# A change to a kernel

A Trainium2 kernel in raw Bass. Each change is traced through the code before it is run; then its result is given, and at the end why.

## The inputs

From the reference program:

~~~python
kernel_name = 'mk_macaron_d2_jaxref_r8_0ed636'
~~~

The reference program's inputs, by name, type and shape:

~~~text
L0_attn_x: float32 [1, 2048, 128]
L0_attn_A_log: float32 [128, 16]
L0_attn_W_B: float32 [16, 128]
L0_attn_W_C: float32 [128, 16]
L0_attn_D_skip: float32 [128]
L0_attn_log_dt: float32 [128]
L0_attn_W_in: float32 [256, 128]
L0_attn_b_in: float32 [256]
L0_attn_W_out: float32 [128, 128]
L0_attn_b_out: float32 [128]
L0_attn_ln_g: float32 [128]
L0_attn_ln_b: float32 [128]
L0_ffn_router_w: float32 [128, 8]
L0_ffn_router_b: float32 [8]
L0_ffn_expert_w: float32 [8, 128, 128]
L0_ffn_expert_b: float32 [8, 128]
L1_attn_Wq: float32 [128, 128]
L1_attn_Wk: float32 [128, 128]
L1_attn_Wv: float32 [128, 128]
L1_attn_Wo: float32 [128, 128]
L1_ffn_w1_w: float32 [512, 128]
L1_ffn_w1_s: float32 [512]
L1_ffn_w2_w: float32 [512, 128]
L1_ffn_w2_s: float32 [512]
L1_ffn_h1_w: float32 [512, 512]
L1_ffn_h1_s: float32 [512]
L1_ffn_h2_w: float32 [512, 512]
L1_ffn_h2_s: float32 [512]
L1_ffn_w3_w: float32 [128, 512]
L1_ffn_w3_s: float32 [128]
~~~

## The kernel

This version passes the check below. Parts that the changes do not touch are left out, as marked.

~~~python
import math
from contextlib import ExitStack
import numpy as np
import concourse.bass as bass
from concourse import mybir
F32 = mybir.dt.float32
F32R = mybir.dt.float32r
BF16 = mybir.dt.bfloat16
I32 = mybir.dt.int32
ALU = mybir.AluOpType
ACT = mybir.ActivationFunctionType
AX = mybir.AxisListType
P = 128
T = 2048
D = 128
NT = T // P
CH = 512
NC = T // CH
TPC = CH // P
E = 8
S = 16
HID = 512
HB = HID // P
NH = 16
DK = D // NH
G = 4
EPS = 1e-5
NEG = -1e30
SCALE = 1.0 / math.sqrt(DK)
LAG = 6
PARTS = 3
PAIRS = [(a, b) for a in range(PARTS) for b in range(PARTS)]
KR = len(PAIRS) * DK
MR = 2
COL = {}
# ... lines 36 to 38 left out
NCOL = sum(n for _, n in COL.values())
ROW = {}
for _name, _n in (("router_b", E), ("expert_b", E * D), ("b_out", D), ("log_dt", D), ("A_log", S * D)):
    ROW[_name] = (sum(n for _, n in ROW.values()), _n)
NROW = sum(n for _, n in ROW.values())
BIAS_ROWS = (0, 64, 96)
class Mark:
    def __init__(self, owner):
        self.owner, self.used, self.value = owner, False, None
class Dmas:
    def __init__(self, sem):
        self.sem, self.n = sem, 0
        self.mark = Mark(self)
class Banks:
    def __init__(self, ids, readers, state):
        self.ids, self.readers, self.state = ids, readers, state
    def take(self):
        free = [b for b in self.ids if b not in self.state["busy"]]
        b = min(free, key=lambda b: self.state["given"].get(b, -1))
        self.state["busy"].add(b)
        return b, list(self.readers[b])
    def give(self, b, *marks):
        self.state["busy"].discard(b)
        self.state["turn"] += 1
        self.state["given"][b] = self.state["turn"]
        self.readers[b] = list(marks)
def wave(gens, lag):
    gens, turn = list(gens), 0
    live = set(range(len(gens)))
    while live:
        for g in sorted(live):
            if turn >= g * lag and next(gens[g], "end") == "end":
                live.discard(g)
        turn += 1
def in_turn(*steps):
    for one in steps:
        yield from one
def build(nc, dram, out):
    ctx = ExitStack()
    with ctx:
        queues = {n: [] for n in ("tensor", "vector", "scalar", "gpsimd", "sync")}
        sems = {n: ctx.enter_context(nc.semaphore(f"done_{n}")) for n in ("tensor", "vector", "scalar", "gpsimd")}
        def put(engine, instruction, after=(), arms=False):
            m = Mark(engine)
            for a in after:
                a.used = True
            queues[engine].append((instruction, list(after), m, "arms" if arms else None))
            return m
        def dmas(name):
            return Dmas(ctx.enter_context(nc.semaphore(name)))
        def dma(group, dst, src, after=(), engine="sync"):
            for a in after:
                a.used = True
            group.n += 1
            queues[engine].append((lambda e: e.dma_start(dst, src), list(after), None, group))
        PE = lambda f, after=(): put("tensor", f, after)
        DVE = lambda f, after=(): put("vector", f, after)
        SC = lambda f, after=(): put("scalar", f, after)
        GP = lambda f, after=(): put("gpsimd", f, after)
        top = [nc.sbuf_base]
        def sb(name, shape, dt=F32):
            size = int(np.prod(shape[1:])) * mybir.dt.size(dt)
            t = nc.alloc_sbuf_tensor_at(name, shape, dt, offset=(top[0] + 31) // 32 * 32)
            top[0] = (top[0] + 31) // 32 * 32 + size
            return t
        psum = ctx.enter_context(nc.psum_tensor("psum", [P, 8, CH], F32))
        readers = {b: [] for b in range(8)}
        bank_state = {"busy": set(), "given": {}, "turn": 0}
        X = sb("X", [P, NT, D])
        XT = sb("XT", [P, NC, CH])
        xn = sb("xn", [P, NC, TPC, D])
        stats = sb("stats", [P, NT, 6])
        meanvar = sb("meanvar", [P, NT, 2])
        vareps = sb("vareps", [P, NT])
# ... lines 113 to 123 left out
        FW = {"w1": (0, HID), "w2": (HID, HID), "h1": (2 * HID, HB * HID), "h2": (2 * HID + HB * HID, HB * HID),
              "w3": (2 * HID + 2 * HB * HID, HB * D)}
        NFW = 2 * HID + 2 * HB * HID + HB * D
        NFC = NFW // CH
# ... lines 128 to 141 left out
        lg = sb("lg", [P, NC, TPC, E])
        mx = sb("mx", [P, NC, TPC])
        ex = sb("ex", [P, NC, TPC, E])
        den = sb("den", [P, NC, TPC])
        hot = sb("hot", [P, NC, TPC, E])
        gates = sb("gates", [P, NC, TPC, E])
        half = sb("half", [P, NC, 2, D])
        winT = sb("winT", [P, 2 * D])
        woutT = sb("woutT", [P, D])
        wbT = sb("wbT", [P, S])
        wcT = sb("wcT", [S, D])
        meanw = sb("meanw", [P, P])
        dtc = sb("dtc", [P, 3])
# ... lines 155 to 163 left out
        XP = sb("XP", [P, T])
        ZS = sb("ZS", [P, T])
        th = sb("th", [P, NC, CH])
        Bt = sb("Bt", [P, S, NT])
        U = sb("U", [P, S * NT])
        H = sb("H", [P, S * NT])
        Ysb = sb("Ysb", [P, NT, S])
        xmT = sb("xmT", [S, T])
        YT = sb("YT", [P, NC, CH])
# ... lines 173 to 175 left out
        QS, PR = 4, 8
# ... lines 177 to 184 left out
        rope = sb("rope", [P, 2, 2, CH])
# ... lines 186 to 206 left out
        def col(name, n=0):
            return cols[:, COL[name][0] + n:COL[name][0] + n + 1]
        def row(name):
            return rows[:, ROW[name][0]:ROW[name][0] + ROW[name][1]]
# ... lines 211 to 223 left out
        ld_idx = dmas("ld_idx")
# ... lines 225 to 235 left out
        dma(ld_att, wo[:], dram["WoT"])
        dma(ld_att, identb[:], dram["identb"])
        dma(ld_att, mask_qk[:], dram["mask_qk"])
        dma(ld_att, mask_kq[:], dram["mask_kq"])
        fw_in = dmas("fw_in")
        ld_mlp = dmas("ld_mlp")
        dma(ld_mlp, fraw[:], dram["mlp_w"])
        c_half = GP(lambda e: e.memset(neghalf[:], -0.5))
        dma(ld_idx, partsel[:], dram["partsel"], engine="scalar")
        c_mean = GP(lambda e: e.memset(meanw[:], 1.0 / D))
        c_krow = GP(lambda e: e.memset(krow[:], 0.0))
        xw = [[x_in[c].mark] for c in range(NC)]
        xn_readers = [[] for _ in range(NC)]
        xt_readers = [[] for _ in range(NC)]
        def norm(src, writers, c):
            j0 = TPC * c
            for t in range(TPC):
                m = DVE(lambda e, t=t: e.bn_stats(stats[:, j0 + t, :], src(t)), writers if t == 0 else ())
            yield
            for t in range(TPC):
                m = DVE(lambda e, t=t: e.bn_aggr(meanvar[:, j0 + t, :], stats[:, j0 + t, :]), [m] if t == 0 else ())
            ve = GP(lambda e: e.tensor_scalar(vareps[:, j0:j0 + TPC], meanvar[:, j0:j0 + TPC, 1], EPS, None, ALU.add), [m])
            r = GP(lambda e: e.tensor_tensor(rstd[:, j0:j0 + TPC], vareps[:, j0:j0 + TPC], neghalf[:], ALU.pow), [ve, c_half])
            yield
            yield
            for t in range(TPC):
                m = DVE(lambda e, t=t: e.tensor_scalar(xn[:, c, t, :], src(t), meanvar[:, j0 + t, 0:1],
                                                       rstd[:, j0 + t:j0 + t + 1], ALU.subtract, ALU.mult),
                        ([r] + xn_readers[c]) if t == 0 else ())
            yield
            return m
        def turn(c, m, banks):
            b, free = banks.take()
            for t in range(TPC):
                p = PE(lambda e, t=t: e.transpose(psum[:, b, P * t:P * (t + 1)], xn[:, c, t, :], ident[:]),
                       ([m, ld_first.mark] + free) if t == 0 else ())
            xn_readers[c] = [p]
            return b, p
        allb = Banks(list(range(8)), readers, bank_state)
        def split_bias():
            lo, n = ROW["expert_b"][0], E * D + D
            m = SC(lambda e: e.activation(ebparts[:], rows[:, lo:lo + n], ACT.Copy), [ld_rows.mark])
            for r0 in BIAS_ROWS[1:]:
                m = DVE(lambda e, r0=r0: e.tensor_tensor(rows[r0:P, lo:lo + n], rows[r0:P, lo:lo + n], ebparts[r0:P, :], ALU.subtract), [m])
                m = SC(lambda e, r0=r0: e.activation(ebparts[r0:P, :], rows[r0:P, lo:lo + n], ACT.Copy), [m])
            return m
        def check_mlp_weights():
            rounded = SC(lambda e: e.activation(fw[:], fraw[:], ACT.Copy), [ld_mlp.mark])
            red = [[], []]
            for n in range(NFC):
                i, w = n % 2, slice(CH * n, CH * (n + 1))
                m = GP(lambda e, i=i, w=w: e.tensor_tensor(lowdiff[:, i, :], fraw[:, w], fw[:, w].bitcast(F32), ALU.subtract),
                       [rounded] + red[i])
                m = DVE(lambda e, i=i, n=n: e.tensor_reduce(lowmax[:, n:n + 1], lowdiff[:, i, :], AX.X, ALU.max, apply_absolute_value=True), [m])
                red[i] = [m]
                yield
            dma(fw_in, fw[:].bitcast(F32), fraw[:], red[0] + red[1])
            yield
            m = DVE(lambda e: e.tensor_reduce(lowtop[:], lowmax[:], AX.X, ALU.max), [m])
            m = GP(lambda e: e.partition_all_reduce(lowall[:], lowtop[:], P, bass.bass_isa.ReduceOp.max), [m])
            yield
            flagged[0] = DVE(lambda e: e.tensor_scalar(flag[:], lowall[:], 0.0, None, ALU.is_gt), [m])
        def ssm_params(g):
            lo, hi = math.log(1e-8), float(np.log(np.float32(1.0 - 1e-8)))
            r1 = SC(lambda e: e.activation(rowsA[:].rearrange("p s d -> p (s d)"), row("A_log"), ACT.Exp), [ld_rows.mark])
            rd = SC(lambda e: e.activation(row("log_dt"), row("log_dt"), ACT.Exp))
            rd = DVE(lambda e: e.tensor_scalar(row("log_dt"), row("log_dt"), 1e-4, 1.0, ALU.max, ALU.min), [rd])
            yield
            a = SC(lambda e: e.activation(dtc[:, 0:1], col("log_dt"), ACT.Exp), [ld_cols.mark])
            m = SC(lambda e: e.activation(loga[:], cols[:, COL["A_log"][0]:COL["A_log"][0] + S], ACT.Exp))
            yield
            a = DVE(lambda e: e.tensor_scalar(dtc[:, 1:2], dtc[:, 0:1], 1e-4, 1.0, ALU.max, ALU.min), [a])
            r1 = DVE(lambda e: e.scalar_tensor_tensor(rowsA[:], rowsA[:], -1.0, row("log_dt").unsqueeze(1).broadcast_to((P, S, D)),
                                                      ALU.mult, ALU.mult), [r1, rd])
            yield
            m = DVE(lambda e: e.tensor_scalar(loga[:], loga[:], dtc[:, 1:2], -1.0, ALU.mult, ALU.mult), [m, a])
            r1 = DVE(lambda e: e.tensor_scalar(rowsA[:], rowsA[:], lo, hi, ALU.max, ALU.min), [r1])
            yield
            m = DVE(lambda e: e.tensor_scalar(loga[:], loga[:], lo, hi, ALU.max, ALU.min), [m])
            b, free = allb.take()
            p = PE(lambda e, b=b: e.matmul(psum[:, b, 0:1], meanw[:], dtc[:, 1:2], start=True, stop=True), [a, c_mean] + free)
            g["dtm"] = SC(lambda e, b=b: e.activation(dtc[:, 2:3], psum[:, b, 0:1], ACT.Copy), [p])
            allb.give(b, g["dtm"])
            for s in range(S):
                pw = SC(lambda e, s=s: e.activation(powers[:, s, :], steps[:], ACT.Exp, scale=loga[:, s:s + 1]),
                        [m, ld_idx.mark])
                if s % 2:
                    yield
            g["decay"] = SC(lambda e: e.activation(decay[:], rowsA[:], ACT.Exp, scale=back[:, 0:1]), [r1])
            yield
            for q in range(S * P // CH):
                b, free = allb.take()
                p = PE(lambda e, q=q, b=b: e.matmul(psum[0:1, b, :], meanw[:, 0:1], powers[:, 4 * q:4 * q + 4, 1:P + 1],
                                                    start=True, stop=True), [pw] + free)
                m = SC(lambda e, q=q, b=b: e.activation(krow[:, 4 * q:4 * q + 4, 0:P],
                                                        psum[0:1, b, :].rearrange("p (s t) -> p s t", s=4), ACT.Copy), [p, c_krow])
                allb.give(b, m)
                yield
            scratch = nc.dram_tensor("kernel_rows", [S, 2 * P], F32, kind="Internal").ap()
            k_out, k_in = dmas("k_out"), dmas("k_in")
            dma(k_out, scratch.rearrange("s t -> (s t)").unsqueeze(0), krow[:].rearrange("p s t -> p (s t)"), [m])
            skew = bass.AP(tensor=scratch.tensor, offset=scratch.offset, ap=[[1, P], [2 * P, S], [1, P]])
            dma(k_in, toep[:], skew, [k_out.mark])
            g["toep"] = k_in.mark
            m = GP(lambda e: e.tensor_copy(carry[:], powers[:, :, 0:1].broadcast_to((P, S, NT))), [pw])
            g["carry"] = GP(lambda e: e.memset(carry[:, :, 0:1], 0.0), [m])
            yield
        def moe(c, ebias):
# ... lines 344 to 364 left out
            yield
            m = DVE(lambda e: e.scalar_tensor_tensor(hot[:, c, :, :], lg[:, c, :, :], 0.0, revidx[:], ALU.is_ge, ALU.mult), [m, ld_idx.mark])
            yield
            m = DVE(lambda e: e.tensor_reduce(mx[:, c, :], hot[:, c, :, :], AX.X, ALU.max), [m])
            d = DVE(lambda e: e.tensor_reduce(den[:, c, :], ex[:, c, :, :], AX.X, ALU.add), [x])
            yield
            m = DVE(lambda e: e.tensor_tensor(hot[:, c, :, :], hot[:, c, :, :], mx[:, c, :].unsqueeze(2).broadcast_to(full), ALU.is_equal), [m])
            d = DVE(lambda e: e.reciprocal(den[:, c, :], den[:, c, :]), [d])
            yield
            gated = DVE(lambda e: e.scalar_tensor_tensor(gates[:, c, :, :], hot[:, c, :, :], 0.5, den[:, c, :].unsqueeze(2).broadcast_to(full),
                                                         ALU.mult, ALU.mult), [d, m])
            done = []
            for t in range(TPC):
                j = TPC * c + t
                bs, last = [], []
                for h in range(2):
                    b, free = allb.take()
                    PE(lambda e, b=b, h=h: e.matmul(psum[:, b, :], partsel[:], ebparts[:, CH * h:CH * (h + 1)], start=True, stop=False),
                       free + [ebias, ld_idx.mark])
                    p = PE(lambda e, b=b, h=h, t=t: e.matmul(psum[:, b, :], XT[:, c, P * t:P * (t + 1)], mw[:, CH * h:CH * (h + 1)],
                                                             start=False, stop=True))
                    bs.append(b)
                    last.append(p)
                acc = [X[:, j, :], half[:, c, t % 2, :]]
                prev = [gated, None]
                for k in range(4):
                    for h in range(2):
                        e_id = 4 * h + k
                        src = psum[:, bs[h], P * k:P * (k + 1)]
                        gate = gates[:, c, t, e_id:e_id + 1]
                        w = ([last[h]] if k == 0 else []) + ([prev[h]] if prev[h] else [])
                        if h == 1 and k == 0:
                            w += half_readers.get((c, t % 2), [])
                            prev[h] = DVE(lambda e, a=acc[h], src=src, gate=gate: e.tensor_scalar(a, src, gate, None, ALU.mult), w)
                        else:
                            prev[h] = DVE(lambda e, a=acc[h], src=src, gate=gate:
                                          e.scalar_tensor_tensor(a, src, gate, a, ALU.mult, ALU.add), w)
                    if k < 3:
                        yield
                for h in range(2):
                    allb.give(bs[h], prev[h])
                m = GP(lambda e, a=acc: e.tensor_tensor(a[0], a[0], a[1], ALU.add), prev)
                half_readers[(c, t % 2)] = [m]
                done.append(m)
                yield
            xt_readers[c] = [last[1]]
            xw[c] = [done[-1]]
        half_readers = {}
        ssm_state = {}
        def ssm_front(c):
            tok = slice(CH * c, CH * (c + 1))
            m = yield from norm(lambda t: X[:, TPC * c + t, :], xw[c], c)
            xw[c] = [GP(lambda e: e.tensor_tensor(X[:, TPC * c:TPC * (c + 1), :], X[:, TPC * c:TPC * (c + 1), :],
                                                  xn[:, c, :, :], ALU.add), [m])]
            xn_readers[c] = list(xw[c]) + [m]
            m = yield from norm(lambda t: xn[:, c, t, :], [m], c)
            b, p = turn(c, m, allb)
            yield
            xt = SC(lambda e, b=b: e.activation(XT[:, c, :], psum[:, b, :], ACT.Identity, bias=col("ln_b"), scale=col("ln_g")),
                    [p, ld_cols.mark] + xt_readers[c])
            allb.give(b, xt)
            yield
            b, free = allb.take()
            p = PE(lambda e, b=b: e.matmul(psum[:, b, :], winT[:, 0:D], XT[:, c, :], start=True, stop=True),
                   [xt, ld_ssm.mark] + free)
            xp = SC(lambda e, b=b: e.activation(XP[:, tok], psum[:, b, :], ACT.Identity, bias=col("b_x")), [p])
            allb.give(b, xp)
            b, free = allb.take()
            p = PE(lambda e, b=b: e.matmul(psum[:, b, :], winT[:, D:2 * D], XT[:, c, :], start=True, stop=True), free)
            xt_readers[c] = [p]
            yield
            z = DVE(lambda e, b=b: e.tensor_scalar(ZS[:, tok], psum[:, b, :], col("b_z"), None, ALU.add), [p])
            allb.give(b, z)
            tz = SC(lambda e: e.activation(th[:, c, :], ZS[:, tok], ACT.Tanh, scale=0.5), [z])
            b, free = allb.take()
            for t in range(TPC):
                j = TPC * c + t
                pb = PE(lambda e, j=j, t=t, b=b: e.matmul(psum[:, b, S * t:S * (t + 1)], XP[:, P * j:P * (j + 1)], wbT[:], start=True, stop=True),
                        ([xp] + free) if t == 0 else ())
            yield
            bt = DVE(lambda e, b=b: e.tensor_scalar(Bt[:, :, TPC * c:TPC * (c + 1)].rearrange("p s j -> p j s"),
                                                    psum[:, b, 0:S * TPC].rearrange("p (j s) -> p j s", s=S), dtc[:, 2:3], None, ALU.mult),
                     [pb, params["dtm"]])
            allb.give(b, bt)
            zs = DVE(lambda e: e.scalar_tensor_tensor(ZS[:, tok], th[:, c, :], 1.0, ZS[:, tok], ALU.add, ALU.mult), [tz])
            ssm_state[c] = (xp, zs, bt)
            yield
        def ssm_conv(g):
            m = ssm_state[NC - 1][2]
            b, free = allb.take()
            for s in range(S):
                p = PE(lambda e, s=s, b=b: e.matmul(psum[:, b, NT * s:NT * (s + 1)], decay[:, s, :], Bt[:, s, :], start=True, stop=True),
                       ([m, g["decay"]] + free) if s == 0 else ())
            u = SC(lambda e, b=b: e.activation(U[:], psum[:, b, 0:S * NT], ACT.Copy, scale=1.0 / D), [p])
            allb.give(b, u)
            h = DVE(lambda e: e.tensor_tensor_scan(H[:], carry[:].rearrange("p s j -> p (s j)"), U[:], 0.0, ALU.mult, ALU.add), [u, g["carry"]])
            b, free = allb.take()
            for s in range(S):
                PE(lambda e, s=s, b=b: e.matmul(psum[:, b, NT * s:NT * (s + 1)], toep[:, s, :], Bt[:, s, :], start=True, stop=False),
                   [g["toep"]] + free)
                p = PE(lambda e, s=s, b=b: e.matmul(psum[:, b, NT * s + 1:NT * (s + 1)], powers[:, s, 0:P], H[:, NT * s:NT * (s + 1) - 1],
                                                    start=False, stop=True), [h])
            y = SC(lambda e, b=b: e.activation(Ysb[:].rearrange("p j s -> p s j"), psum[:, b, 0:S * NT].rearrange("p (s j) -> p s j", s=S), ACT.Copy), [p])
            allb.give(b, y)
            ssm_state["y"] = y
        def ssm_tail(c, ebias):
            tok = slice(CH * c, CH * (c + 1))
            xp, zs, _ = ssm_state[c]
            b, free = allb.take()
            for t in range(TPC):
                p = PE(lambda e, t=t, b=b: e.matmul(psum[0:S, b, P * t:P * (t + 1)], Ysb[:, TPC * c + t, :], mirror[:], start=True, stop=True),
                       ([ssm_state["y"]] + free) if t == 0 else ())
            xm = SC(lambda e, b=b: e.activation(xmT[:, tok], psum[0:S, b, :], ACT.Copy), [p])
            allb.give(b, xm)
            yield
            b, free = allb.take()
            p = PE(lambda e, b=b: e.matmul(psum[:, b, :], wcT[:], xmT[:, tok], start=True, stop=True), [xm] + free)
            yield
            y1 = DVE(lambda e, b=b: e.scalar_tensor_tensor(YT[:, c, :], XP[:, tok], col("D_skip"), psum[:, b, :], ALU.mult, ALU.add), [p, xp])
            allb.give(b, y1)
            yield
            y2 = DVE(lambda e: e.scalar_tensor_tensor(YT[:, c, :], YT[:, c, :], 0.5, ZS[:, tok], ALU.mult, ALU.mult), [y1, zs])
            b, free = allb.take()
            for t in range(TPC):
                PE(lambda e, t=t, b=b: e.matmul(psum[:, b, P * t:P * (t + 1)], partsel[:], ebparts[:, E * D:E * D + D], start=True, stop=False),
                   ([y2, ebias] + free) if t == 0 else ())
                p = PE(lambda e, t=t, b=b: e.matmul(psum[:, b, P * t:P * (t + 1)], YT[:, c, P * t:P * (t + 1)], woutT[:], start=False, stop=True))
            yield
            m = DVE(lambda e, b=b: e.tensor_tensor(X[:, TPC * c:TPC * (c + 1), :], psum[:, b, :].rearrange("p (t d) -> p t d", t=TPC),
                                                   X[:, TPC * c:TPC * (c + 1), :], ALU.add), [p] + xw[c])
            allb.give(b, m)
            xw[c] = [m]
            yield
        def W(name, kb, ob):
            width = D if name == "w3" else HID
            lo = FW[name][0] + kb * width + ob * P
            return slice(lo, lo + P)
        mlp_readers = {k: [] for k in [(n, i) for n in ("in", "hid0", "hid1", "th") for i in range(2)] + [("g", i) for i in range(4)]}
        mlp_count = [0]
        def products(jobs, after):
            def arms(e, last):
                def all_jobs(dt):
                    for b, high, low, weights in jobs:
                        n = len(weights)
                        for i, (act, w) in enumerate([(x, k) for k in range(n) for x in (high[k], low[k])]):
                            act, wt = (act, fw[:, weights[w]]) if dt is None else (act.bitcast(dt), fw[:, weights[w]].bitcast(dt))
                            m = e.matmul(psum[:, b, :], wt, act, start=i == 0, stop=i == 2 * n - 1)
                    last(m)
                with e.If_eq(low_flag[0], zero[0]):
                    all_jobs(None)
                with e.Else():
                    all_jobs(F32)
            return put("tensor", arms, after, arms=True)
        def mlp(c, ring, enter, late, store=None):
            q = c % 2
            def keep(dst, ob, value, m, engine):
                hi = SC(lambda e: e.activation(hidH[:, dst, q, ob, :], value, ACT.Copy), [m] + late + (mlp_readers[(f"hid{dst}", q)] if ob == 0 else []))
                return put(engine, lambda e: e.tensor_tensor(hidL[:, dst, q, ob, :], value, hidH[:, dst, q, ob, :].bitcast(F32), ALU.subtract), [hi])
# ... lines 523 to 582 left out
        MLP_IN = 5
        def mlps(gens, beside, per_step):
            def steps(c, n):
                for _ in range(n):
                    next(gens[c], None)
                    if c >= NC - 2:
                        for _ in range(per_step):
                            next(beside, None)
            def pair(cs, stages):
                for n in stages:
                    for c in cs:
                        steps(c, n)
# ... lines 595 to 604 left out
        def attention(enter, late):
            sbanks = Banks([0, 1, 2], readers, bank_state)
            pvb = 3
            mbanks = Banks([4, 5, 6], readers, bank_state)
            side = Banks([7], readers, bank_state)
            ones_v = GP(lambda e: e.memset(vaug[:], 1.0), enter)
            k_ones = {c: dmas(f"k_ones{c}") for c in range(NC)}
            ld_rope = {c: dmas(f"rope{c}") for c in range(NC)}
            k_in = {c: dmas(f"k_rows{c}") for c in range(NC)}
            q_in = {s: dmas(f"q_rows{s}") for s in range(NC * G)}
# ... lines 615 to 617 left out
            part_rows = nc.dram_tensor("part_rows", [NC, 2, PARTS, P, CH], BF16, kind="Internal").ap()
            rope_r, kp_r, qp_r, rt_r = [[], []], [], [], []
            slot_r = {}
            v_done = {}
            b4 = DVE(lambda e: e.memset(psum[:, pvb, :], 0.0), readers[pvb])
            readers[pvb] = [b4]
            def prepare(c, work):
                i = c % 2
                free_keys = enter if c < NC // 2 else late
                dma(k_ones[c], ks[c][KR:KR + MR, :, :].rearrange("p h t -> p (h t)"), dram["ones"].broadcast_to((MR, NH * CH)), free_keys)
                for k in range(2):
                    dma(ld_rope[c], rope[:, i, k, :], dram["rope"][k, :, CH * c:CH * (c + 1)], enter + rope_r[i])
                m = yield from norm(lambda t: X[:, TPC * c + t, :], xw[c], c)
                b, p = turn(c, m, work)
                xt = SC(lambda e, b=b: e.activation(XT[:, c, :], psum[:, b, :], ACT.Copy), [p] + xt_readers[c])
                work.give(b, xt)
                yield
                for what in range(2):
                    parts = [qparts[:, n, :] if what == 0 else kparts[:, n, :] for n in range(PARTS)]
                    old = qp_r if what == 0 else kp_r
                    m = []
                    for k in range(2):
                        b, free = work.take()
                        p = PE(lambda e, b=b, k=k, what=what: e.matmul(psum[:, b, :], wide[:, 2 * what + k, :], XT[:, c, :], start=True, stop=True),
                               [xt, ld_att.mark] + free)
                        m.append(DVE(lambda e, b=b, k=k: e.tensor_tensor(rt[:, k, :], psum[:, b, :], rope[:, i, k, :], ALU.mult),
                                     [p, ld_rope[c].mark] + enter + rt_r))
                        work.give(b, m[-1])
                    if what == 1:
                        rope_r[i] = [m[-1]]
                    yield
                    m = GP(lambda e: e.tensor_tensor(rt[:, 0, :], rt[:, 0, :], rt[:, 1, :], ALU.add), m)
                    m = SC(lambda e, parts=parts: e.activation(parts[0], rt[:, 0, :], ACT.Copy), [m] + old)
                    m = GP(lambda e, parts=parts: e.tensor_tensor(rt[:, 0, :], rt[:, 0, :], parts[0], ALU.subtract), [m])
                    yield
                    m = SC(lambda e, parts=parts: e.activation(parts[1], rt[:, 0, :], ACT.Copy), [m])
                    m = GP(lambda e, parts=parts: e.tensor_tensor(parts[2], rt[:, 0, :], parts[1], ALU.subtract), [m])
                    rt_r[:] = [m]
                    if what == 1:
                        dma(k_out[c], part_rows[c, 1].rearrange("n p t -> p n t"), kparts[:], [m])
                        for r, (_, n) in enumerate(PAIRS):
                            dma(k_in[c], ks[c][DK * r:DK * (r + 1), :, :],
                                part_rows[c, 1, n].rearrange("(h d) t -> d h t", d=DK), [k_out[c].mark])
                        kp_r[:] = [k_out[c].mark]
                    else:
                        dma(q_out[c], part_rows[c, 0].rearrange("n p t -> p n t"), qparts[:], [m])
                        qp_r[:] = [q_out[c].mark]
                    yield
                b, free = work.take()
                for t in range(TPC):
                    p = PE(lambda e, b=b, t=t: e.matmul(psum[:, b, P * t:P * (t + 1)], XT[:, c, P * t:P * (t + 1)], wide[:, 4, :], start=True, stop=True),
                           free if t == 0 else ())
                xt_readers[c] = [p]
                v = SC(lambda e, b=b: e.activation(vaug[:, TPC * c:TPC * (c + 1), :, 0:DK],
                                                   psum[:, b, :].rearrange("p (t h d) -> p t h d", t=TPC, h=NH), ACT.Copy), [p, ones_v])
                work.give(b, v)
                v_done[c] = v
                yield
            def load_q(s):
                c, g = divmod(s, NH // G)
                for r, (n, _) in enumerate(PAIRS):
                    dma(q_in[s], qs[s % QS][DK * r:DK * (r + 1), :, :],
                        part_rows[c, 0, n, G * DK * g:G * DK * (g + 1)].rearrange("(h d) t -> d h t", d=DK),
                        [q_out[c].mark] + (enter if s % QS < QS // 2 else late) + slot_r.get(s % QS, []))
            mcount = [0]
            def max_units(s):
                c, g = divmod(s, NH // G)
                i = s % 2
                for hh in range(G):
                    h = G * g + hh
                    for t in range(TPC):
                        keys = P * (TPC * c + t + 1)
                        for k in range(c + 1):
                            n = min(CH, keys - CH * k)
                            diag = k == c
                            b, free = mbanks.take()
                            p = PE(lambda e, b=b, t=t, k=k, n=n, hh=hh, h=h, diag=diag:
                                   e.matmul(psum[:, b, 0:n], qs[s % QS][0:KR, hh, P * t:P * (t + 1)], ks[k][0:KR, h, 0:n],
                                            start=True, stop=not diag), free + [q_in[s].mark, k_in[k].mark])
                            if diag:
                                p = PE(lambda e, b=b, n=n: e.matmul(psum[:, b, n - P:n], identb[:], mask_qk[:], start=False, stop=True))
                            m = DVE(lambda e, b=b, n=n, hh=hh, t=t, k=k: e.tensor_reduce(mpart[:, i, hh, t, k:k + 1], psum[:, b, 0:n], AX.X, ALU.max), [p] + enter)
                            mbanks.give(b, m)
                            yield
                m = DVE(lambda e: e.tensor_reduce(mall[:, i, :, :].rearrange("p t h -> p h t"), mpart[:, i, :, :, 0:c + 1], AX.X, ALU.max, negate=True), [m])
                m = DVE(lambda e: e.tensor_copy(mneg[:, i, :, 0, :], mall[:, i, :, :]), [m])
                m = DVE(lambda e: e.tensor_tensor(mneg[:, i, :, 1, :], mall[:, i, :, :], mneg[:, i, :, 0, :], ALU.subtract), [m])
                b, free = side.take()
                pt = psum[:, b, :].bitcast(BF16)
                for t in range(TPC):
                    p = PE(lambda e, t=t: e.transpose(pt[0:MR * G, P * t:P * (t + 1)], mneg[:, i, t, :, :].rearrange("p m h -> p (m h)"), identb[:]),
                           ([m] + free) if t == 0 else ())
                m = DVE(lambda e: e.tensor_copy(mrow[:, i, :], pt[0:MR * G, 0:CH]), [p] + ([m_in[s - 2].mark] if s >= 2 else []))
                side.give(b, m)
                for r in range(MR):
                    dma(m_in[s], qs[s % QS][KR + r:KR + r + 1, :, :], mrow[G * r:G * (r + 1), i, :], [m], engine="gpsimd")
            def exact(s, other, side_work, tail):
                c, g = divmod(s, NH // G)
                n_tiles = TPC * (c + 1)
                exps, used = {}, {}
                def scores(k, hh):
                    lo = max(0, k - TPC * c) * P
                    h = G * g + hh
                    b, free = sbanks.take()
                    diag = k >= TPC * c
                    p = PE(lambda e, b=b: e.matmul(psum[:, b, lo:CH], ks[k // TPC][:, h, P * (k % TPC):P * (k % TPC + 1)], qs[s % QS][:, hh, lo:CH], start=True, stop=not diag),
                           free + [m_in[s].mark, k_in[k // TPC].mark, k_ones[k // TPC].mark])
                    if diag:
                        p = PE(lambda e, b=b: e.matmul(psum[:, b, lo:lo + P], identb[:], mask_kq[:], start=False, stop=True))
                    i = pr_count[0] % PR
                    pr_count[0] += 1
                    used[(k, hh)] = i
                    x = SC(lambda e, b=b: e.activation(prob[:, i, lo:CH], psum[:, b, lo:CH], ACT.Exp, scale=SCALE), [p] + late + prob_r[i])
                    sbanks.give(b, x)
                    exps[k] = x
                def values(k):
                    lo = max(0, k - TPC * c) * P
                    first, end = k == 0, k == n_tiles - 1
                    for hh in range(G):
                        h, i = G * g + hh, used[(k, hh)]
                        p = PE(lambda e, h=h, hh=hh, i=i: e.matmul(psum[32 * hh:32 * hh + DK + 1, pvb, lo:CH], vaug[:, k, h, :], prob[:, i, lo:CH],
                                                                   start=first, stop=end, skip_group_check=True),
                               [exps[k]] + (readers[pvb] if first else []) + [v_done[k // TPC]])
                    for hh in range(G):
                        prob_r[used[(k, hh)]] = [p]
                    return p
                for k in range(n_tiles):
                    for hh in range(G):
                        if hh == 2 and k > 0:
                            pv = values(k - 1)
                        scores(k, hh)
                        next(other, None)
                    side_work()
                    if k == 1 and tail:
                        tail()
                pv = values(n_tiles - 1)
                for _ in other:
                    pass
                slot_r[s % QS] = [pv]
                ev = DVE(lambda e: e.tensor_copy(cu[:], psum[:, pvb, :]), [pv] + cu_r)
                readers[pvb] = [ev]
                def finish():
                    b, free = side.take()
                    for t in range(TPC):
                        p = PE(lambda e, t=t, b=b: e.transpose(psum[:, b, P * t:P * (t + 1)], cu[:, P * t:P * (t + 1)], ident[:]), ([ev] + free) if t == 0 else ())
# ... lines 763 to 765 left out
                    m = DVE(lambda e: e.tensor_tensor(cx[:, :, G * g * DK:G * (g + 1) * DK].rearrange("p t (h d) -> p t h d", h=G), view[:, :, :, 0:DK],
                                                      rl[:].unsqueeze(3).broadcast_to((P, TPC, G, DK)), ALU.mult), [m] + (cx_r if g == 0 else []))
                    side.give(b, m)
                    if g < NH // G - 1:
                        return
# ... lines 771 to 773 left out
                    cx_r[:] = [p]
                    m = SC(lambda e, b=b: e.activation(cxT[:], psum[:, b, :], ACT.Copy), [p] + cxt_r)
                    side.give(b, m)
                    b, free = side.take()
                    for t in range(TPC):
                        p = PE(lambda e, t=t, b=b: e.matmul(psum[:, b, P * t:P * (t + 1)], cxT[:, P * t:P * (t + 1)], wo[:], start=True, stop=True),
                               ([m] + free) if t == 0 else ())
                    cxt_r[:] = [p]
                    m = DVE(lambda e, b=b: e.tensor_tensor(X[:, TPC * c:TPC * (c + 1), :], psum[:, b, :].rearrange("p (t d) -> p t d", t=TPC),
                                                           X[:, TPC * c:TPC * (c + 1), :], ALU.add), [p] + xw[c])
                    side.give(b, m)
                    xw[c] = [m]
                return finish
            prob_r = [[] for _ in range(PR)]
            pr_count = [0]
            cu_r, cx_r, cxt_r = [], [], []
            n_steps = NC * (NH // G)
            def begin():
                yield from prepare(0, side)
                load_q(0)
                load_q(1)
                yield from prepare(1, side)
                for s in range(2):
                    yield from max_units(s)
            def run(beside):
                tail = None
                for s in range(n_steps):
                    c, g = divmod(s, NH // G)
                    if g == 0:
                        jobs = prepare(c + 2, side) if c + 2 < NC else iter(())
                    if s == n_steps - 2:
                        jobs = beside
                    def side_work(jobs=jobs):
                        next(jobs, None)
                    if s + 2 < n_steps:
                        if g == NH // G - 1:
                            for _ in jobs:
                                pass
                        load_q(s + 2)
                        other = max_units(s + 2)
                    else:
                        other = iter(())
                    tail = exact(s, other, side_work, tail)
                tail()
            return begin, run
        low_flag, zero = [None], [None]
        params, flagged = {}, [None]
        ebias = split_bias()
        def scales_of_mlps():
            m = DVE(lambda e: e.tensor_scalar(glu_s[:, 0, :], cols[:, COL["w1_s"][0]:COL["w1_s"][0] + HB], 0.5, None, ALU.mult), [ld_cols.mark])
            m = DVE(lambda e: e.tensor_tensor(glu_s[:, 1, :], glu_s[:, 0, :], cols[:, COL["w2_s"][0]:COL["w2_s"][0] + HB], ALU.mult), [m])
            return DVE(lambda e: e.tensor_scalar(ws3[:], col("w3_s"), 0.5, None, ALU.mult), [ld_cols.mark])
        wave([in_turn(moe(c, ebias), ssm_front(c)) for c in range(NC)][:1]
             + [in_turn(moe(1, ebias), ssm_front(1)), ssm_params(params)]
             + [in_turn(moe(c, ebias), ssm_front(c)) for c in range(2, NC)] + [check_mlp_weights()], LAG)
        ssm_conv(params)
        wave([in_turn(ssm_tail(c, ebias), moe(c, ebias)) for c in range(NC)], LAG)
        scales = scales_of_mlps()
        def read_flag(e):
            low_flag[0] = e.alloc_register("low_part_flag")
            e.reg_load(low_flag[0], flag[0:1, 0:1])
            zero[0] = e.alloc_register("no_low")
            e.reg_mov(zero[0], 0)
        def barrier():
            return [next(m for f, _, m, _ in reversed(queues[n]) if m is not None and f is not read_flag)
                    for n in ("tensor", "vector", "scalar", "gpsimd")]
        PE(read_flag, [flagged[0]])
        y_out = dmas("y_out")
        yv = out.rearrange("b (j p) d -> p (b j) d", p=P)
        def store(c, m):
            dma(y_out, yv[:, TPC * c:TPC * (c + 1), :], X[:, TPC * c:TPC * (c + 1), :], [m])
        def inputs(gens):
            for _ in range(MLP_IN):
                for c in (0, 1):
                    next(gens[c])
                    yield
        entered = barrier()
        late = list(entered)
        gens = {c: mlp(c, allb, entered + [scales], late) for c in range(NC)}
# ... lines 853 to 859 left out
        gens = {c: mlp(c, ring if c < 2 else allb, [], late2, store) for c in range(NC)}
# ... lines 861 to 891 left out
        def _(e):
            emit("sync", e)
            e.wait_ge(y_out.sem, 16 * y_out.n)
        @block.gpsimd
        def _(e):
            emit("gpsimd", e)
        @block.scalar
        def _(e):
            emit("scalar", e)
        @block.vector
        def _(e):
            emit("vector", e)
        @block.tensor
        def _(e):
            emit("tensor", e)
def kernel(**inputs):
# ... lines 908 to 923 left out
    arrays["revidx"] = np.tile(np.arange(E, 0, -1, dtype=np.float32), TPC)[None]
# ... lines 925 to 951 left out
    arrays["rope"] = c(np.stack([np.tile(cos8, (NH, 1)), np.tile(sin8, (NH, 1))]))
    nc = bacc.Bacc("TRN2", target_bir_lowering=False, num_devices=1)
    dram, fed = {}, {}
    for name, v in arrays.items():
        fed[f"in_{name}"] = v
        dram[name] = nc.dram_tensor(f"in_{name}", v.shape, mybir.dt.from_np(v.dtype), kind="ExternalInput").ap()
    out = nc.dram_tensor("out", (1, T, D), F32, kind="ExternalOutput").ap()
# ... lines 959 to 962 left out
~~~

## The check

Each version is built for the chip and then run in the instruction-level simulator with its race detector on. The run must end, and the outputs must be finite and agree with the reference within bounds. A version can fail by a data race, a semaphore race, a deadlock, NaN or inf, wrong values, a read of memory that it has not written, or a refusal by the build. The simulator fills memory that was never written with NaN and refuses most reads of bytes that still belong to an earlier tile. The race detector takes semaphore waits and drains, with what follows from them, as order. Queue order serves between TensorE's matmuls and transposes, except in the row-tile case below; on another engine it does not order a compute instruction's write after an earlier compute instruction's read, whatever the distance. It also counts as data races, when nothing orders them, two engines on one PSUM bank and 32-partition quadrant, reads included; two matmuls from different row tiles of one tiling mode into one bank and quadrant; and two Pool instructions in which different Q7 cores both read or both write the same 16 partitions, the cores being counted from each operand's start partition. A wait on an engine's compute instruction covers its earlier compute instructions. Most reads of SBUF or PSUM bytes last written under another tensor's name are refused, padding included.

## Change 1, to the kernel above

~~~diff
--- before.py
+++ after.py
@@ -62,13 +62,10 @@
         self.state["turn"] += 1
         self.state["given"][b] = self.state["turn"]
         self.readers[b] = list(marks)
-def wave(gens, lag):
-    gens, turn = list(gens), 0
-    live = set(range(len(gens)))
+def wave(entries):
+    live, turn = list(entries), 0
     while live:
-        for g in sorted(live):
-            if turn >= g * lag and next(gens[g], "end") == "end":
-                live.discard(g)
+        live = [(start, g) for start, g in live if turn < start or next(g, "end") != "end"]
         turn += 1
 def in_turn(*steps):
     for one in steps:
@@ -145,7 +142,8 @@
         den = sb("den", [P, NC, TPC])
         hot = sb("hot", [P, NC, TPC, E])
         gates = sb("gates", [P, NC, TPC, E])
-        half = sb("half", [P, NC, 2, D])
+        half = sb("half", [P, 2, 2, D])
+        rest = sb("rest", [P, 2, 2, 2, D])
         winT = sb("winT", [P, 2 * D])
         woutT = sb("woutT", [P, D])
         wbT = sb("wbT", [P, S])
@@ -254,7 +252,7 @@
             yield
             for t in range(TPC):
                 m = DVE(lambda e, t=t: e.bn_aggr(meanvar[:, j0 + t, :], stats[:, j0 + t, :]), [m] if t == 0 else ())
-            ve = GP(lambda e: e.tensor_scalar(vareps[:, j0:j0 + TPC], meanvar[:, j0:j0 + TPC, 1], EPS, None, ALU.add), [m])
+            ve = DVE(lambda e: e.tensor_scalar(vareps[:, j0:j0 + TPC], meanvar[:, j0:j0 + TPC, 1], EPS, None, ALU.add), [m])
             r = GP(lambda e: e.tensor_tensor(rstd[:, j0:j0 + TPC], vareps[:, j0:j0 + TPC], neghalf[:], ALU.pow), [ve, c_half])
             yield
             yield
@@ -275,10 +273,12 @@
         def split_bias():
             lo, n = ROW["expert_b"][0], E * D + D
             m = SC(lambda e: e.activation(ebparts[:], rows[:, lo:lo + n], ACT.Copy), [ld_rows.mark])
+            yield
             for r0 in BIAS_ROWS[1:]:
                 m = DVE(lambda e, r0=r0: e.tensor_tensor(rows[r0:P, lo:lo + n], rows[r0:P, lo:lo + n], ebparts[r0:P, :], ALU.subtract), [m])
                 m = SC(lambda e, r0=r0: e.activation(ebparts[r0:P, :], rows[r0:P, lo:lo + n], ACT.Copy), [m])
-            return m
+                yield
+            ebias[:] = [m]
         def check_mlp_weights():
             rounded = SC(lambda e: e.activation(fw[:], fraw[:], ACT.Copy), [ld_mlp.mark])
             red = [[], []]
@@ -380,31 +380,36 @@
                 for h in range(2):
                     b, free = allb.take()
                     PE(lambda e, b=b, h=h: e.matmul(psum[:, b, :], partsel[:], ebparts[:, CH * h:CH * (h + 1)], start=True, stop=False),
-                       free + [ebias, ld_idx.mark])
+                       free + ebias + [ld_idx.mark])
                     p = PE(lambda e, b=b, h=h, t=t: e.matmul(psum[:, b, :], XT[:, c, P * t:P * (t + 1)], mw[:, CH * h:CH * (h + 1)],
                                                              start=False, stop=True))
                     bs.append(b)
                     last.append(p)
-                acc = [X[:, j, :], half[:, c, t % 2, :]]
-                prev = [gated, None]
-                for k in range(4):
-                    for h in range(2):
-                        e_id = 4 * h + k
-                        src = psum[:, bs[h], P * k:P * (k + 1)]
-                        gate = gates[:, c, t, e_id:e_id + 1]
-                        w = ([last[h]] if k == 0 else []) + ([prev[h]] if prev[h] else [])
-                        if h == 1 and k == 0:
-                            w += half_readers.get((c, t % 2), [])
-                            prev[h] = DVE(lambda e, a=acc[h], src=src, gate=gate: e.tensor_scalar(a, src, gate, None, ALU.mult), w)
-                        else:
-                            prev[h] = DVE(lambda e, a=acc[h], src=src, gate=gate:
-                                          e.scalar_tensor_tensor(a, src, gate, a, ALU.mult, ALU.add), w)
-                    if k < 3:
-                        yield
-                for h in range(2):
-                    allb.give(bs[h], prev[h])
-                m = GP(lambda e, a=acc: e.tensor_tensor(a[0], a[0], a[1], ALU.add), prev)
-                half_readers[(c, t % 2)] = [m]
+                x_sum, half_sum, rest_sum, other = X[:, j, :], half[:, c % 2, t % 2, :], rest[:, c % 2, t % 2, 0, :], rest[:, c % 2, t % 2, 1, :]
+                def start(to, h, k, after):
+                    return SC(lambda e, t=t, h=h, k=k, b=bs[h]: e.activation(to, psum[:, b, P * k:P * (k + 1)], ACT.Copy,
+                                                                           scale=gates[:, c, t, 4 * h + k:4 * h + k + 1]), [last[h]] + list(after))
+                def add(to, h, k, after):
+                    return DVE(lambda e, t=t, h=h, k=k, b=bs[h]: e.scalar_tensor_tensor(to, psum[:, b, P * k:P * (k + 1)],
+                                                                                      gates[:, c, t, 4 * h + k:4 * h + k + 1], to, ALU.mult, ALU.add),
+                               [last[h]] + after)
+                old = half_readers.get((c % 2, t % 2), [])
+                c1 = start(rest_sum, 0, 3, old + [gated])
+                b1 = start(half_sum, 1, 0, ())
+                c2 = start(other, 1, 3, ())
+                a1 = add(x_sum, 0, 0, [c1] + xw[c])
+                b1 = add(half_sum, 1, 1, [b1, c2])
+                yield
+                a1 = add(x_sum, 0, 1, [a1])
+                b1 = add(half_sum, 1, 2, [b1])
+                c1 = GP(lambda e, a=rest_sum, b=other: e.tensor_tensor(a, a, b, ALU.add), [c2])
+                yield
+                a1 = add(x_sum, 0, 2, [a1])
+                allb.give(bs[0], a1)
+                allb.give(bs[1], b1)
+                m = GP(lambda e, a=half_sum, b=rest_sum: e.tensor_tensor(a, a, b, ALU.add), [b1, c1])
+                m = GP(lambda e, a=x_sum, b=half_sum: e.tensor_tensor(a, a, b, ALU.add), [a1, m])
+                half_readers[(c % 2, t % 2)] = [m]
                 done.append(m)
                 yield
             xt_readers[c] = [last[1]]
@@ -455,9 +460,11 @@
             for s in range(S):
                 p = PE(lambda e, s=s, b=b: e.matmul(psum[:, b, NT * s:NT * (s + 1)], decay[:, s, :], Bt[:, s, :], start=True, stop=True),
                        ([m, g["decay"]] + free) if s == 0 else ())
+            yield
             u = SC(lambda e, b=b: e.activation(U[:], psum[:, b, 0:S * NT], ACT.Copy, scale=1.0 / D), [p])
             allb.give(b, u)
             h = DVE(lambda e: e.tensor_tensor_scan(H[:], carry[:].rearrange("p s j -> p (s j)"), U[:], 0.0, ALU.mult, ALU.add), [u, g["carry"]])
+            yield
             b, free = allb.take()
             for s in range(S):
                 PE(lambda e, s=s, b=b: e.matmul(psum[:, b, NT * s:NT * (s + 1)], toep[:, s, :], Bt[:, s, :], start=True, stop=False),
@@ -487,7 +494,7 @@
             b, free = allb.take()
             for t in range(TPC):
                 PE(lambda e, t=t, b=b: e.matmul(psum[:, b, P * t:P * (t + 1)], partsel[:], ebparts[:, E * D:E * D + D], start=True, stop=False),
-                   ([y2, ebias] + free) if t == 0 else ())
+                   ([y2] + ebias + free) if t == 0 else ())
                 p = PE(lambda e, t=t, b=b: e.matmul(psum[:, b, P * t:P * (t + 1)], YT[:, c, P * t:P * (t + 1)], woutT[:], start=False, stop=True))
             yield
             m = DVE(lambda e, b=b: e.tensor_tensor(X[:, TPC * c:TPC * (c + 1), :], psum[:, b, :].rearrange("p (t d) -> p t d", t=TPC),
@@ -621,12 +628,13 @@
             v_done = {}
             b4 = DVE(lambda e: e.memset(psum[:, pvb, :], 0.0), readers[pvb])
             readers[pvb] = [b4]
+            def load_rope(c):
+                for k in range(2):
+                    dma(ld_rope[c], rope[:, c % 2, k, :], dram["rope"][k, :, CH * c:CH * (c + 1)], enter + rope_r[c % 2])
             def prepare(c, work):
                 i = c % 2
                 free_keys = enter if c < NC // 2 else late
                 dma(k_ones[c], ks[c][KR:KR + MR, :, :].rearrange("p h t -> p (h t)"), dram["ones"].broadcast_to((MR, NH * CH)), free_keys)
-                for k in range(2):
-                    dma(ld_rope[c], rope[:, i, k, :], dram["rope"][k, :, CH * c:CH * (c + 1)], enter + rope_r[i])
                 m = yield from norm(lambda t: X[:, TPC * c + t, :], xw[c], c)
                 b, p = turn(c, m, work)
                 xt = SC(lambda e, b=b: e.activation(XT[:, c, :], psum[:, b, :], ACT.Copy), [p] + xt_readers[c])
@@ -643,8 +651,12 @@
                         m.append(DVE(lambda e, b=b, k=k: e.tensor_tensor(rt[:, k, :], psum[:, b, :], rope[:, i, k, :], ALU.mult),
                                      [p, ld_rope[c].mark] + enter + rt_r))
                         work.give(b, m[-1])
+                        if k == 0:
+                            yield
                     if what == 1:
                         rope_r[i] = [m[-1]]
+                        if c + 2 < NC:
+                            load_rope(c + 2)
                     yield
                     m = GP(lambda e: e.tensor_tensor(rt[:, 0, :], rt[:, 0, :], rt[:, 1, :], ALU.add), m)
                     m = SC(lambda e, parts=parts: e.activation(parts[0], rt[:, 0, :], ACT.Copy), [m] + old)
@@ -711,7 +723,7 @@
                 side.give(b, m)
                 for r in range(MR):
                     dma(m_in[s], qs[s % QS][KR + r:KR + r + 1, :, :], mrow[G * r:G * (r + 1), i, :], [m], engine="gpsimd")
-            def exact(s, other, side_work, tail):
+            def exact(s, other, n_other, side_work, tail):
                 c, g = divmod(s, NH // G)
                 n_tiles = TPC * (c + 1)
                 exps, used = {}, {}
@@ -741,12 +753,16 @@
                     for hh in range(G):
                         prob_r[used[(k, hh)]] = [p]
                     return p
+                due = 0
                 for k in range(n_tiles):
                     for hh in range(G):
                         if hh == 2 and k > 0:
                             pv = values(k - 1)
                         scores(k, hh)
-                        next(other, None)
+                        due += n_other
+                        while due >= G * n_tiles:
+                            due -= G * n_tiles
+                            next(other, None)
                     side_work()
                     if k == 1 and tail:
                         tail()
@@ -789,10 +805,12 @@
             cu_r, cx_r, cxt_r = [], [], []
             n_steps = NC * (NH // G)
             def begin():
-                yield from prepare(0, side)
+                for c in range(2):
+                    load_rope(c)
+                yield from prepare(0, allb)
                 load_q(0)
                 load_q(1)
-                yield from prepare(1, side)
+                yield from prepare(1, allb)
                 for s in range(2):
                     yield from max_units(s)
             def run(beside):
@@ -813,21 +831,19 @@
                         other = max_units(s + 2)
                     else:
                         other = iter(())
-                    tail = exact(s, other, side_work, tail)
+                    tail = exact(s, other, G * TPC * ((s + 2) // (NH // G) + 1) + 1, side_work, tail)
                 tail()
             return begin, run
         low_flag, zero = [None], [None]
         params, flagged = {}, [None]
-        ebias = split_bias()
+        ebias = []
         def scales_of_mlps():
             m = DVE(lambda e: e.tensor_scalar(glu_s[:, 0, :], cols[:, COL["w1_s"][0]:COL["w1_s"][0] + HB], 0.5, None, ALU.mult), [ld_cols.mark])
             m = DVE(lambda e: e.tensor_tensor(glu_s[:, 1, :], glu_s[:, 0, :], cols[:, COL["w2_s"][0]:COL["w2_s"][0] + HB], ALU.mult), [m])
             return DVE(lambda e: e.tensor_scalar(ws3[:], col("w3_s"), 0.5, None, ALU.mult), [ld_cols.mark])
-        wave([in_turn(moe(c, ebias), ssm_front(c)) for c in range(NC)][:1]
-             + [in_turn(moe(1, ebias), ssm_front(1)), ssm_params(params)]
-             + [in_turn(moe(c, ebias), ssm_front(c)) for c in range(2, NC)] + [check_mlp_weights()], LAG)
-        ssm_conv(params)
-        wave([in_turn(ssm_tail(c, ebias), moe(c, ebias)) for c in range(NC)], LAG)
+        wave([(LAG * c, in_turn(moe(c, ebias), ssm_front(c))) for c in range(NC)] + [(1, split_bias()), (2 * LAG, ssm_params(params))])
+        wave([(0, ssm_conv(params)), (0, check_mlp_weights())])
+        wave([(LAG * c, in_turn(ssm_tail(c, ebias), moe(c, ebias))) for c in range(NC)])
         scales = scales_of_mlps()
         def read_flag(e):
             low_flag[0] = e.alloc_register("low_part_flag")
~~~

### Trace

1. Hunks, in order.
   - `wave` takes `(start, generator)` pairs.
   - `half` shrinks to two chunk slots and `rest` is new.
   - `ve` in `norm` moves from Pool to Vector.
   - `split_bias` becomes a generator that fills the list `ebias`.
   - The `moe` expert sum is rebuilt over Scalar, Vector and Pool.
   - `ssm_conv` gains two yields, and `ssm_tail` concatenates `ebias`.
   - `load_rope` is split out of `prepare`, which gains a yield per `what`.
   - `exact` paces `other` by `n_other`.
   - `begin` uses `allb` instead of `side` (bank 7).
   - The waves are rescheduled, and `check_mlp_weights` moves beside `ssm_conv`.

2. `wave`. `turn < start or next(g, "end") != "end"` keeps a waiting generator and drops a finished one; a bare yield returns None, so it stays. Entries run in list order within a turn, chunks before `split_bias`.

3. Is `ebias` filled before it is read? `split_bias` runs at turn 1 (first copy), turn 2 (r0=64) and turn 3 (r0=96). At turn 4 it sets `ebias[:] = [m]`, after chunk 0's step. `norm` takes four yields, so `moe(0)` leaves it at turn 4 at the earliest. The printed yields before `hot`, the max, `is_equal` and `gated` put the first `partsel` matmul at turn 8 or later. The list is changed in place, so the object passed to `moe` and `ssm_tail` holds the mark. Adding `free + ebias + [ld_idx.mark]` is list plus list. The final Scalar copy waits on both Vector subtractions through the chain.

4. `ve` on Vector. It waits on the last `bn_aggr`, and `r` on Pool waits on `ve`. The same chunk's next norm rewrites `meanvar` and `vareps`; could that meet the old reads? The normalising Vector instruction waits on `r`, and `r` waited on `ve`, so both reads are ordered before any later Vector write. Pool's rewrite of `rstd` waits on a Vector mark later than the previous normalise. The operands are plain SBUF fp32, legal there.

5. Expert coverage. For h=0, `c1` takes k=3 and `a1` takes k=0,1,2. For h=1, `b1` starts at k=0 and adds 1 and 2, and `c2` takes k=3. That is eight experts, once each. Pool adds `other` into `rest_sum`, that into `half_sum`, and that into X. The total equals the old sum up to rounding. In the helpers, `to`, `h`, `k` are call parameters and `t`, `b` are defaults, so nothing binds late.

6. Banks in `moe`. In `bs[0]`, Scalar `c1` reads after `last[0]`, and Vector `a1` waits on `c1`. In `bs[1]`, Scalar `b1` and `c2` read after `last[1]`, and Vector waits with `[b1, c2]`. When Vector reads `bs[0]` beside Scalar on `bs[1]` the banks differ, which the Trainium skill's PSUM page allows. `give(bs[0], a1)` and `give(bs[1], b1)` name Vector marks that already follow the Scalar reads. No collision follows.

7. First writers and reuse. `rest_sum`, `other` and `half_sum` are each written by a Scalar copy before any add. Tile t=2 reuses the slot of t=0: `c1` waits on `old`, the final Pool add, which follows Pool's reads of `other`, `rest_sum` and `half_sum` and, through its waits, Vector's. `b1` and `c2` sit behind `c1` on Scalar and cannot issue before that wait passes.

8. Do chunks 0 and 2 collide in `half[:, c % 2]`? Each tile takes three turns. If experts start at turn p, chunk 0 fills p..p+11, and chunk 2, starting 12 turns later, begins at p+12. Slot key `(0, 0)` then returns chunk 0's t=2 mark, and `(0, 1)` its t=3 mark. The second moe round waits on the first round's marks. Chunks 1 and 3 behave alike.

9. X and gates. `a1` waits `[c1] + xw[c]`. `c1` waited on `gated`, which orders Vector's own read of `gates`. Later rewrites of `gates` follow a norm that waits on `xw[c]`, the last Pool add, which waited on `a1` and, through `m`, on `b1`; Vector also waited on `c2`. Scalar's reads are covered as well. A `[P,1]` scale is something ACTIVATE takes as a pointer operand; `Copy` has its own operand handling, and the Trainium skill does not forbid a pointer scale there. The activation tables page says bias and scale work as immediates or per-partition pointers, whatever table is read.

10. Bank supply. Two chunks in their expert phase hold four banks. `ssm_front` chunks hold one each over a yield, with one more taken and given inside a step. That is about seven of eight at worst, subject to the left-out part of `moe`.

11. Schedule of `params`. `ssm_params` starts at turn 12 and sets `dtm` at turn 16. `ssm_front(0)` starts no earlier than turn 20, so there is no missing key. Chunk 3 starts last and runs the same steps, so its `bt` is still the last Vector write of `Bt`, and `m = ssm_state[NC - 1][2]` covers the others.

12. `ssm_conv` holds a bank over one yield beside `check_mlp_weights`, which takes none. The wave drains both, so `ssm_state["y"]` and `flagged[0]` exist before use. `lowdiff` reuse still waits on `red[i]`, and `fw_in` on both reducers.

13. Rope. `begin` loads slots 0 and 1 behind `enter`. `prepare(0)` sets `rope_r[0]` to the last Vector product, then `load_rope(2)` waits on it; likewise 1 then 3. Each chunk has its own semaphore with two DMAs, and the readers wait on `ld_rope[c].mark`. Every awaited mark was queued earlier, so no cycle forms.

14. Pacing. `max_units(s')` has 16(c'+1) yields and one closing portion; `n_other` equals that count. Step s=2 (c=0, s'=4): 33 calls over 16 places. Step s=0: 17 over 16. Step s=13 (s'=15): 65 over 64. Each generator ends inside its step, and the trailing `for _ in other` remains. At s=14 the iterator is empty and `next(other, None)` is harmless. `side` is taken and given inside one portion.

15. `prepare(0, allb)` may take bank 3, which was zeroed by `b4`. The take returns `readers[3]`, so the write waits on `b4`; the give stores the new reader, and `values` waits on `readers[pvb]` at k=0. The rows that `values` does not write then hold finite old data rather than zeros. The printed context product takes only `view[..., 0:DK]`, so they should be unused; `finish` is partly left out. The new yield comes after `work.give`, so `prepare` still holds nothing across yields.

16. Could the altered bank rotation leave bank 7 busy when `max_units(0)` calls `side.take()`? That depends on what `mlp` holds across yields, which is left out. The printed lines show no holder.

17. Space. `half` loses 2048 bytes per partition and `rest` adds 4096, so the net growth is 2 KiB. The total cannot be formed from the printed lines.

18. Weighing. No printed line leads to a fault. The riskiest new access is Scalar's unwaited start of `half_sum` on a reused slot, closed by `c1 = start(rest_sum, 0, 3, old + [gated])` ahead of it on the same queue. What remains open is space and the bank rotation beside `mlp`. The forecast is a pass.

Verdict before the run: it passes the check (chance of passing: 82 in 100).

### Result

The version passed the check.

## Why change 1 passed

A near version failed with a data race:

~~~text
PsumBankConflict: PSUM bank conflict (core 0): Activation READ(psum) and the earlier DVE READ(psum) both use PSUM bank 4, partitions 0-31, and nothing orders them: the earlier instruction is DVE instruction #43 and engine Activation is only synchronized with DVE instructions through #42.
[cut]
~~~

From that version to this one:

~~~diff
--- before.py
+++ after.py
@@ -395,9 +395,9 @@
                                [last[h]] + after)
                 old = half_readers.get((c % 2, t % 2), [])
-                b1 = start(half_sum, 1, 0, old + [gated])
-                c1 = start(rest_sum, 0, 3, ())
+                c1 = start(rest_sum, 0, 3, old + [gated])
+                b1 = start(half_sum, 1, 0, ())
                 c2 = start(other, 1, 3, ())
-                a1 = add(x_sum, 0, 0, [gated] + xw[c])
-                b1 = add(half_sum, 1, 1, [b1])
+                a1 = add(x_sum, 0, 0, [c1] + xw[c])
+                b1 = add(half_sum, 1, 1, [b1, c2])
                 yield
                 a1 = add(x_sum, 0, 1, [a1])
@@ -406,6 +406,6 @@
                 yield
                 a1 = add(x_sum, 0, 2, [a1])
-                allb.give(bs[0], a1, c2)
-                allb.give(bs[1], b1, c2)
+                allb.give(bs[0], a1)
+                allb.give(bs[1], b1)
                 m = GP(lambda e, a=half_sum, b=rest_sum: e.tensor_tensor(a, a, b, ALU.add), [b1, c1])
                 m = GP(lambda e, a=x_sum, b=half_sum: e.tensor_tensor(a, a, b, ALU.add), [a1, m])
~~~

Each expert tile has two PSUM banks, and the change lets Scalar read both beside Vector. Scalar's `c1` reads `bs[0]`, and its `b1` and `c2` read `bs[1]`; Vector's `add` calls read both. The deciding rule is in the check's statement and on the Trainium skill's PSUM page: two engines on one bank and quadrant must be ordered, reads included.

Two lines order them: `a1 = add(x_sum, 0, 0, [c1] + xw[c])` and `b1 = add(half_sum, 1, 1, [b1, c2])`. The later adds follow on Vector, so `allb.give(bs[0], a1)` and `allb.give(bs[1], b1)` cover Scalar's reads too.

The near version had `[gated] + xw[c]` and `[b1]`. Its Scalar read by `c1` and Vector read by `a1` of `bs[0]` were both held by `gated` and `last[0]`, but not by each other. The message reports an Activation read and DVE instruction #43 on bank 4, with Activation synchronized only through #42. Likely #42 is `gated`, and #43 is `a1`, the next Vector instruction queued, against `c1`. The same gap stood on `bs[1]` between `c2` and the first `b1` add; that pair is not named. On a chip the PSUM page gives `PSUM_COLLISION` and mostly wrong reads; not run.

The trace in hindsight. Step 6 decided it: it paired Scalar's and Vector's reads bank by bank and found the waits on `c1` and `[b1, c2]`. Step 18 ranked the reuse of `half_sum` as riskiest, though the near run broke on the bank sharing of step 6.

Step 3's "turn 8 or later" counts four norm yields that `moe` would run in its left-out lines; the four printed yields alone give turn 4, where chunk 0 steps before `split_bias` fills `ebias`. Step 10's "seven of eight" and step 16's open bank question were partly guesses, and step 17 had no total. The pass settles that the space and the banks sufficed, and that the pointer scale on `Copy` was accepted by the build.

To carry over. When part of a PSUM reader's work moves to a second engine, list every read of each bank by engine and find the wait that orders each pair, then check that the marks given back with the bank cover both engines.
